# A change to a kernel

A Trainium2 kernel in Tile for eight cores. Each change is traced through the code before it is run; then its result is given, and at the end why.

## The reference

~~~python
import numpy as np
import jax
import jax.numpy as jnp
def _softmax(x, axis=-1):
    return jax.nn.softmax(x, axis=axis)
def _gelu(x):
    return jax.nn.gelu(x, approximate=True)
def _silu(x):
    return jax.nn.silu(x)
def _sigmoid(x):
    return jax.nn.sigmoid(x)
def _layernorm(x, axis=-1, eps=1e-05):
    m = jnp.mean(x, axis=axis, keepdims=True)
    v = jnp.var(x, axis=axis, keepdims=True)
    return (x - m) / jnp.sqrt(v + eps)
def _scatter_add(tgt, idx, src, axis=0):
    return tgt.at[idx].add(src)
def _segment_sum(src, seg, n):
    return jax.ops.segment_sum(src, seg, n)
kernel_name = 'mk_adj_resnorm_d1_adj_r2_c4870f'
def setup_float32(seed: int=0):
    np.random.seed(seed)
    _w = jnp.asarray
    def _rec_inputs():
        import jax
        import jax.numpy as jnp
        _gk = jax.random.key(0)
        x = -0.001547 + 1.001 * jax.random.normal(jax.random.fold_in(_gk, 1), (1354, 64), jnp.float32)
        _w = (1.0 + jnp.arange(1354, dtype=jnp.float32)) ** (-0.5)
        _w = _w / _w.mean()
        _pij = jnp.clip(0.0118168 * _w[:, None] * _w[None, :], 0.0, 1.0)
        _a = jax.random.uniform(jax.random.fold_in(_gk, 2), (1354, 1354)) < _pij
        _a = jnp.logical_or(_a, jnp.eye(1354, dtype=bool))
        _af = _a.astype(jnp.float32)
        _af = _af * jax.random.uniform(jax.random.fold_in(_gk, 3), (1354, 1354), jnp.float32, 0.05, 1)
        adj = _af
        return (x, adj)
    x, adj = _rec_inputs()
    def _L0_gnn_setup():
        import jax, jax.numpy as jnp
        import numpy as np
        def _laplacian(A):
            d = jnp.sum(A, axis=-1)
            dinv = 1.0 / jnp.sqrt(d)
            return A * dinv[:, None] * dinv[None, :]
        def _poly(A, theta):
            t = jax.nn.sigmoid(theta)
            N = A.shape[-1]
            P = jnp.eye(N, dtype=A.dtype)
            seg = P
            for i in range(theta.shape[0]):
                seg = seg @ A
                P = P + seg * t[i]
            return P
        key = jax.random.key(0)
        k1, k2, k3, k4 = jax.random.split(key, 4)
        N, DIN, DOUT, K_CHEB = (2048, 64, 64, 2)
        return {'x': jax.random.normal(k1, (N, DIN), dtype=jnp.float32), 'A': jax.random.uniform(k2, (N, N), dtype=jnp.float32), 'theta': jax.random.normal(k3, (K_CHEB,), dtype=jnp.float32), 'W': jax.random.normal(k4, (DOUT, DIN), dtype=jnp.float32) / np.float32(np.sqrt(DIN)), 'b': jnp.zeros((DOUT,), dtype=jnp.float32), 'k': 4}
    _L0_gnn_all = _L0_gnn_setup()
    _L0_gnn_in = {k: v for k, v in _L0_gnn_all.items() if k in ('theta', 'W', 'b')}
    del _L0_gnn_all
    return {'x': x, 'adj': adj, 'L0_gnn_theta': _L0_gnn_in['theta'], 'L0_gnn_W': _L0_gnn_in['W'], 'L0_gnn_b': _L0_gnn_in['b']}
def reference_float32(x, adj, L0_gnn_theta, L0_gnn_W, L0_gnn_b):
    import jax
    import jax.numpy as jnp
    def _L0_gnn_ref(x, A, theta, W, b, k):
        import jax, jax.numpy as jnp
        import numpy as np
        def _laplacian(A):
            d = jnp.sum(A, axis=-1)
            dinv = 1.0 / jnp.sqrt(d)
            return A * dinv[:, None] * dinv[None, :]
        def _poly(A, theta):
            t = jax.nn.sigmoid(theta)
            N = A.shape[-1]
            P = jnp.eye(N, dtype=A.dtype)
            seg = P
            for i in range(theta.shape[0]):
                seg = seg @ A
                P = P + seg * t[i]
            return P
        S = _laplacian(A)
        S = _poly(S, theta)
        S = _laplacian(S)
        rank = jnp.argsort(jnp.argsort(-S, axis=-1), axis=-1)
        mask = jnp.where(rank < k, jnp.float32(1.0), jnp.float32(0.0))
        S = S * mask
        x = S @ x
        return x @ W.T + b
    x = _layernorm(x + _L0_gnn_ref(x, adj, L0_gnn_theta, L0_gnn_W, L0_gnn_b, 4), axis=-1)
    return x
_drawn_inputs = setup_float32
def setup_float32(seed=0):
    import zlib
    import numpy as np
    out = dict(_drawn_inputs(seed))
    spreads = {'L0_gnn_b': (0.0, 0.1)}
    factors = {'L0_gnn_theta': 64.0}
    for name, (base, spread) in spreads.items():
        noise = np.random.default_rng([zlib.crc32(name.encode()), seed]).standard_normal(out[name].shape)
        drawn = base * np.exp(spread * noise) if base else spread * noise
        out[name] = jnp.asarray(drawn.astype(out[name].dtype))
    for name, factor in factors.items():
        out[name] = (out[name] * factor).astype(out[name].dtype)
    return out
def setup_inputs():
    return {k: jnp.asarray(v).astype(jnp.bfloat16) for k, v in setup_float32(0).items()}
def reference(**inputs):
    out = reference_float32(**{k: v.astype(jnp.float32) for k, v in inputs.items()})
    return jax.tree.map(lambda v: v.astype(jnp.bfloat16), out)
~~~

## The kernel

This version passes the check below.

~~~python
import numpy as np
import concourse.bass as bass
from concourse import mybir
BF = mybir.dt.bfloat16
F32 = mybir.dt.float32
ALU = mybir.AluOpType
ACTF = mybir.ActivationFunctionType
ET = mybir.EngineType
N = 1354
R = 170
NT = 11
NB = 11
HB = (80, 90)
HO = (0, 80)
def region(b, h):
    c, o = (b // 2, b % 2) if b < 6 else ((3, 0), (4, 0), (3, 1), (5, 0), (4, 1))[b - 6]
    return c, o * R + HO[h]
def col(t):
    return 10 if t == 10 else 2 * t if t < 5 else 2 * (t - 5) + 1
CH = [(0, 256), (256, 512), (512, 768), (768, 1024), (1024, 1280), (1280, N)]
def input_shard_spec():
    return {}
def kernel(tc, ins, outs):
    nc = tc.nc
    x, A, theta, W, bias, out = (
        ins["x"], ins["adj"], ins["L0_gnn_theta"], ins["L0_gnn_W"], ins["L0_gnn_b"], outs[0],
    )
    G8 = [list(range(8))]
    sync = mybir.DependencyInfo(mybir.DependencyClass.Sync, mybir.DependencyReason.DATA)
    tab = np.zeros((8, 128, 26), np.float32)
    for r in range(8):
        for m in range(16):
            tab[r, 16 * r + m, m] = 1.0
        for m in range(min(10, 74 - 10 * r)):
            tab[r, 10 * r + m, 16 + m] = 1.0
    tabd = nc.inline_tensor(tab.reshape(1024, 26), name="rank_rows")
    oned = nc.inline_tensor(np.ones((48, 1), np.float32), name="ones")
    pid = nc.sync.partition_id()
    apid = nc.scalar.partition_id()
    with tc.sbuf_pool(name="sb", bufs=1) as sb, tc.psum_pool(name="ps", bufs=2) as pp, tc.psum_pool(name="pT", bufs=1) as pT:
        def ps(shape, dt=F32):
            return pp.tile(shape, dt, tag="ps", name="ps")
        def st(shape, dt, name):
            return sb.tile(shape, dt, name=name)
        Aa = st([128, NT, N], BF, "Aa")
        own = st([96, 2, 128 * NT], BF, "own")
        ATf = st([128, NT * R + 48], BF, "ATf")
        Lf = st([128, NT * R + 48], BF, "Lf")
        AT = ATf[:, 0:NT * R].rearrange("p (t r) -> p t r", r=R)
        L = Lf[:, 0:NT * R].rearrange("p (t r) -> p t r", r=R)
        E = st([128, 26], F32, "E")
        Ed = st([128, 11, 16], F32, "Ed")
        junk = st([96, 2, N], BF, "junk")
        ident = st([128, 128], BF, "ident")
        idf = st([128, 128], F32, "idf")
        zz = st([128, 2 * R], BF, "zz")
        xj = st([128, 10, 64], BF, "xj")
        xl = st([74, 64], BF, "xl")
        xT = st([64, NB, 128], BF, "xT")
        cen = st([64, 64], BF, "cen")
        xW = st([128, NB, 64], BF, "xW")
        Wt = st([64, 64], BF, "Wt")
        WT = st([64, 64], BF, "WT")
        xo = st([96, 2, 64], BF, "xo")
        bb = st([96, 64], BF, "bb")
        xb = st([96, 2, 64], F32, "xb")
        xbm = st([96, 2], F32, "xbm")
        th = st([128, 2], BF, "th")
        tt = st([128, 2], F32, "tt")
        eps = st([96, 1], F32, "eps")
        warm = st([96, 1], F32, "warm")
        sg = [st([128, 2 * R], BF, f"sg{i}") for i in range(3)]
        Gh = [st([128, 2 * R + 48], BF, f"Gh{i}") for i in range(3)]
        xWh = st([128, 6, 64], BF, "xWh")
        xbc = st([96, 2, 64], F32, "xbc")
        sco = st([96, 2], F32, "sco")
        epb = st([96, 2], F32, "epb")
        W6 = (2 * R, 2 * R, 2 * R, 2 * R, 2 * R, R)
        Gt = [st([128, W6[i] + 80], F32, f"G{i}") for i in range(6)]
        St = [st([128, W6[i] + 48], BF, f"S{i}") for i in range(6)]
        dk = st([128, 11], F32, "dk")
        sel = st([66, 11], BF, "sel")
        lk = st([128, 11], F32, "lk")
        rd = st([128, 11], F32, "rd")
        u0 = st([128, 11, 1], BF, "u0")
        yk = st([128, 11], F32, "yk")
        u1 = st([128, 11, 2], BF, "u1")
        yo = st([96, 2], F32, "yo")
        wo = st([96, 2], F32, "wo")
        res = st([96, 2, 64], BF, "res")
        every = st([80, 16, 64], BF, "every")
        every10 = st([40, 2, 64], BF, "every10")
        dp = st([96, 2, 2], F32, "dp")
        dsum = st([96, 2], F32, "dsum")
        sdo = st([96, 2], F32, "sdo")
        sto = st([96, 2], F32, "sto")
        yt = st([96, 2], F32, "yt")
        co = st([96, 2], F32, "co")
        cj = st([128, 11], F32, "cj")
        e = st([128, 11], F32, "e")
        ic3 = st([128, 6, 11], BF, "ic3")
        icS = st([66, 128], BF, "icS")
        icT = st([66, 11, 128], BF, "icT")
        t8 = st([96, 2, 8], F32, "t8")
        top = st([96, 2, 15, 8], F32, "top")
        TT = st([128, 2, 3, 8, 32], F32, "TT")
        cand = st([128, 2, 3, 3, 8], F32, "cand")
        with tc.collective(replica_groups=G8, shared_outs=[dk[:], yk[:], cj[:], every[:], every10[:]], sems=5) as cc, \
                tc.manual_schedule(engines={ET.PE, ET.Activation, ET.DVE, ET.SP, ET.Pool}):
            s_d, s_y, s_w, s_o, s_p = cc.sems
            nc.vector.memset(eps[:], 1e-5)
            nc.scalar.dma_start(out=th[:], in_=theta[:].partition_broadcast(128))
            nc.scalar.activation(warm[:], eps[:], ACTF.Sigmoid)
            def own_rows(dst, src, eng, pid, eng1, r1):
                v = src[0:1280, :].rearrange("(b m) j -> b m j", m=128)
                ra = nc.s_assert_within(pid * 10 + 1280, 0, 1350)
                rb = nc.s_assert_within(pid * 10 + 1284 - ((pid + 1) >> 3) * 70, 0, 1348,
                                        skip_runtime_bounds_check_because="10 * rank + 1284, 70 less on rank 7")
                eng.dma_start(out=dst[0:80, 0], in_=v[0:5, bass.ds(pid * 16, 16), :])
                eng1.dma_start(out=dst[0:80, 1], in_=v[5:10, bass.ds(r1 * 16, 16), :])
                eng.dma_start(out=dst[80:84, 1], in_=src[bass.ds(ra, 4), :])
                eng.dma_start(out=dst[84:90, 1], in_=src[bass.ds(rb, 6), :])
            def load_rows(i, t0=0, t1=10, after=None):
                c0, c1 = CH[i]
                d = nc.sync.dma_start(out=Aa[:, t0:t1, c0:c1],
                                      in_=A[128 * t0:128 * t1, c0:c1].rearrange("(t p) j -> p t j", p=128))
                if after is not None:
                    tc.add_manual_dep(d.ins, after.ins.name, sync,
                                      reason="exchanges go ahead of the rows in the DMA queue")
            def load_last(i, after=None):
                c0, c1 = CH[i]
                d = nc.sync.dma_start(out=Aa[0:74, 10, c0:c1], in_=A[1280:N, c0:c1])
                if after is not None:
                    tc.add_manual_dep(d.ins, after.ins.name, sync,
                                      reason="exchanges go ahead of the rows in the DMA queue")
            own_rows(own[:, :, 0:N], A, nc.sync, pid, nc.scalar, apid)
            nc.sync.dma_start(out=xj[:], in_=x[0:1280, :].rearrange("(p b) f -> p b f", b=10))
            load_rows(0, 0, 7)
            nc.sync.dma_start(out=E[:], in_=tabd[bass.ds(pid * 128, 128), :])
            nc.gpsimd.memset(ident[:], 0.0)
            nc.gpsimd.affine_select(out=ident[:], in_=ident[:], compare_op=ALU.not_equal, fill=1.0, base=0,
                                    pattern=[[-1, 128]], channel_multiplier=1)
            nc.gpsimd.memset(yk[64:128, 10:11], 0.0)
            nc.gpsimd.memset(cj[64:128, 10:11], 1.0)
            nc.gpsimd.dma_start(out=dk[80:128, 10:11], in_=oned[:, :])
            nc.gpsimd.dma_start(out=xl[:], in_=x[1280:N, :])
            nc.gpsimd.dma_start(out=Wt[:], in_=W[:, :])
            nc.gpsimd.memset(cen[:], -1.0 / 64)
            nc.gpsimd.affine_select(out=cen[:], in_=cen[:], compare_op=ALU.not_equal, fill=1.0 - 1.0 / 64, base=0,
                                    pattern=[[-1, 64]], channel_multiplier=1)
            nc.vector.memset(zz[:], 0.0)
            nc.vector.memset(own[:, :, N:], 0.0)
            for i in range(4):
                nc.vector.memset(Gt[i][:, W6[i]:], 0.0)
            nc.vector.memset(Gt[3][:, R:R + 8], 0.0)
            nc.vector.memset(Gt[4][:], 0.0)
            nc.vector.memset(Gt[5][:], 0.0)
            for i in range(6):
                nc.vector.memset(St[i][:, W6[i]:], 0.0)
            for i in range(3):
                nc.vector.memset(Gh[i][:, 2 * R:], 0.0)
            nc.vector.memset(xo[:], 0.0)
            nc.vector.memset(dp[:], 0.5)
            nc.vector.memset(ATf[:, NT * R:], 0.0)
            nc.vector.memset(Lf[:, NT * R:], 0.0)
            nc.vector.memset(top[:], 0.0)
            nc.vector.memset(t8[:], 0.0)
            nc.vector.tensor_copy(idf[:], ident[:])
            nc.scalar.activation(tt[:], th[:], ACTF.Sigmoid)
            nc.scalar.activation(warm[:], eps[:], ACTF.Abs_reciprocal_sqrt)
            Tf = [pT.tile([128, 512], F32, tag=f"T{i}", name="T") for i in range(6)]
            Tb = [v[:, 0:2 * R] for v in Tf]
            def pair(v):
                return v.rearrange("p (o r) -> p o r", r=R)
            def t_zero(c):
                nc.tensor.matmul(Tb[c][:], zz[:, 0:128], zz[:], start=True, stop=False, skip_group_check=True)
            for c in (0, 1, 2, 3, 4, 5, 0, 1, 2, 3, 4):
                t_zero(c)
            gpid = nc.gpsimd.partition_id()
            def own_sum(h, k):
                m = HB[h]
                i = nc.vector.tensor_scalar(junk[0:m, h, 0:k], own[0:m, h, 0:k], 1.0, 0.0, ALU.mult, ALU.add,
                                            accum_out=dp[0:m, h, 0:1])
                nc.scalar.activation(junk[0:m, h, k:N], own[0:m, h, k:N], ACTF.Copy, accum_out=dp[0:m, h, 1:2])
                return i
            def own_t(h, pa, ts):
                m = HB[h]
                return [nc.tensor.transpose(pa[:, k, 0:m], own[0:m, h, 128 * t:128 * t + 128], ident[0:m, 0:m])
                        for k, t in enumerate(ts)]
            v0, v2, v3 = (Tb[c][:].bitcast(BF) for c in (0, 2, 3))
            pa0 = v3[:, 0:640].rearrange("p (t m) -> p t m", m=80)
            pa3 = v0[:, 0:240].rearrange("p (t m) -> p t m", m=80)
            pa2 = v0[:, 240:330].unsqueeze(1)
            px1 = v2[0:64, 0:256].rearrange("p (b n) -> p b n", n=128)
            pxl = v2[0:64, 256:330]
            own_sum(0, 900)
            own_t(0, pa0, range(8))
            own_t(0, pa3, range(8, 11))
            di = own_sum(1, 900)
            nc.vector.tensor_tensor(dsum[:], dp[:, :, 0], dp[:, :, 1], ALU.add)
            def share_rows(dst, src, sem):
                inc = cc.remote_dma_broadcast_einops(dst[:, 0:10], src[0:80, :], remote_sem=sem,
                                                     repeat="R (b s) f -> S (R s) (b f)", sizes={"s": 16, "b": 5})
                return inc + cc.remote_dma_broadcast_einops(dst[0:80, 10:11], src[80:90, 1:2], remote_sem=sem,
                                                            repeat="R s f -> S (R s) f", sizes={"s": 10})
            inc = share_rows(dk, dsum, s_d)
            cc.wait_inc(s_d, inc, acquire=[dk[:]])
            pa1 = ps([128, 10, 90], BF)
            oi = own_t(1, pa1, range(10))
            own_t(1, pa2, [10])
            nc.vector.tensor_copy(AT[:, 8:, 0:80], pa3)
            nc.vector.tensor_copy(AT[:, 10, 80:R], pa2[:, 0, :])
            nc.vector.tensor_copy(AT[:, 0:8, 0:80], pa0)
            nc.scalar.copy(AT[:, 5:10, 80:R], pa1[:, 5:10])
            nc.vector.tensor_copy(AT[:, 0:5, 80:R], pa1[:, 0:5])
            load_rows(0, 7, 10, oi[4])
            load_last(0)
            load_rows(1, 0, 5)
            xTv = xT[:, 0:10, :].rearrange("d b p -> d (b p)").rearrange("d (p b) -> d b p", b=10)
            px0 = ps([64, 8, 128], BF)
            for b in range(8, 10):
                nc.tensor.transpose(px1[:, b - 8, :], xj[:, b, :], ident[:])
            nc.tensor.transpose(pxl, xl[:], ident[0:74, 0:74])
            nc.scalar.copy(xTv[:, 8:10], px1)
            nc.scalar.copy(xT[:, 10, 0:74], pxl)
            for b in range(8):
                nc.tensor.transpose(px0[:, b, :], xj[:, b, :], ident[:])
            t_zero(3)
            t_zero(2)
            def t_init(c):
                o, i = ((pair(Tb[c][:]), AT[:, 2 * c:2 * c + 2, :]) if c < 3 else
                        (pair(Tb[c][:]), AT[:, 6:9:2, :] if c == 3 else AT[:, 7:11:3, :]) if c < 5 else
                        (Tb[5][:, 0:R], AT[:, 9, :]))
                nc.scalar.activation(o, i, ACTF.Copy, scale=tt[:, 0:1])
            def t_diag(*bs):
                c, o = region(bs[0], 0)
                o += 16 * bs[0]
                k = col(bs[0])
                if len(bs) == 1:
                    w = 16 if bs[0] < 10 else 10
                    v, d = Tb[c][:, o:o + w], Ed[:, k, 0:w]
                else:
                    w = region(bs[1], 0)[1] + 16 * bs[1] - o
                    v = Tf[c][:, o:o + 2 * w].rearrange("p (o w) -> p o w", w=w)[:, :, 0:16]
                    d = Ed[:, k:col(bs[1]) + 1:col(bs[1]) - k, :]
                nc.vector.tensor_tensor(v, v, d, ALU.add)
            nc.scalar.activation(u0[:, :, 0], dk[:], ACTF.Abs_reciprocal_sqrt)
            nc.scalar.activation(sdo[:], dsum[:], ACTF.Abs_reciprocal_sqrt)
            nc.vector.reciprocal(rd[:], dk[:])
            nc.scalar.activation(lk[:], rd[:], ACTF.Copy, scale=tt[:, 1:2])
            def scale_rows(eng, t):
                k = slice(col(t), col(t) + 1)
                if eng is nc.scalar:
                    nc.scalar.activation(L[:, t, :], AT[:, t, :], ACTF.Copy, scale=lk[:, k])
                elif eng is nc.gpsimd:
                    eng.tensor_scalar(L[:, t, :], AT[:, t, :], lk[:, k], None, ALU.mult)
                elif t < 2:
                    return eng.tensor_scalar(L[:, t, :], AT[:, t, :], rd[:, k], tt[:, 1:2], ALU.mult, ALU.mult)
                else:
                    return eng.tensor_scalar(L[:, t, :], AT[:, t, :], lk[:, k], None, ALU.mult)
            li = [scale_rows(nc.vector, t) for t in (0, 1, 2, 3, 4, 6, 10)]
            scale_rows(nc.gpsimd, 9)
            scale_rows(nc.scalar, 5)
            def matvec(pv, m, v):
                for h in range(2):
                    for t in range(NT):
                        o = t * R + HO[h]
                        nc.tensor.matmul(pv[:, h], m[:, o:o + 128], v[:, col(t)],
                                         start=False, stop=(t == NT - 1), skip_group_check=True)
            py = Tb[5][:, R:R + 2].unsqueeze(2)
            matvec(py, ATf, u0)
            nc.scalar.copy(yo[:].unsqueeze(2), py[0:96])
            scale_rows(nc.scalar, 8)
            scale_rows(nc.scalar, 7)
            inc = share_rows(yk, yo, s_y)
            cc.wait_inc(s_y, inc, acquire=[yk[:]])
            nc.gpsimd.tensor_tensor(Ed[:, 0:10], E[:, 0:16].unsqueeze(1).to_broadcast([128, 10, 16]),
                                    dk[:, 0:10].unsqueeze(2).to_broadcast([128, 10, 16]), ALU.mult)
            nc.gpsimd.tensor_tensor(Ed[:, 10, 0:10], E[:, 16:26], dk[:, 10:11].to_broadcast([128, 10]), ALU.mult)
            nc.gpsimd.memset(sel[:], 0.0)
            for z in range(6):
                nc.gpsimd.affine_select(out=sel[:], in_=sel[:], compare_op=ALU.not_equal, fill=1.0, base=-11 * z,
                                        pattern=[[-1, 11]], channel_multiplier=1)
            nc.vector.tensor_copy(u1[:, :, 0], yk[:])
            nc.vector.tensor_tensor(u1[:, :, 1], yk[:], u1[:, :, 0], ALU.subtract)
            nc.vector.tensor_tensor(sdo[:], sdo[:], dsum[:], ALU.mult)
            nc.vector.tensor_scalar(sto[:], sdo[:], tt[0:96, 0:1], None, ALU.mult)
            for h in range(2):
                nc.vector.scalar_tensor_tensor(yt[:, h:h + 1], yo[:, h:h + 1], sto[:, h:h + 1], dsum[:, h:h + 1], ALU.mult, ALU.add)
            load_rows(1, 5, 10, li[0])
            load_last(1)
            load_rows(2, 0, 5)
            load_rows(2, 5, 10)
            load_last(2)
            def block(b, ts=range(NT), h=None):
                n = 128 if b < 10 else 74
                c, o = region(b, h or 0)
                i0, i1 = (0, R) if h is None else (HO[h], HO[h] + HB[h])
                for t in ts:
                    k = 128 if t < 10 else 74
                    nc.tensor.matmul(Tb[c][0:n, o:o + i1 - i0], Aa[0:k, t, 128 * b:128 * b + n], L[0:k, t, i0:i1],
                                     start=(b == 0 and t == 0), stop=(t == NT - 1), skip_group_check=True)
            block(0, (0,))
            pw = ps([64, 64])
            nc.tensor.matmul(pw[:], Wt[:], cen[:], start=True, stop=True, skip_group_check=True)
            nc.scalar.copy(WT[:], pw[:])
            block(0, (1, 5, 2, 3, 9, 4, 8, 6, 10, 7))
            t_init(1)
            nc.scalar.copy(xTv[:, 0:8], px0[:])
            t_init(2)
            block(1, range(4))
            pz = Tb[5][:, R + 8:R + 12].rearrange("p (h z) -> p h z", z=2)
            matvec(pz, Lf, u1)
            block(1, range(4, NT))
            t_diag(2, 3)
            nc.vector.tensor_reduce(wo[:], pz[0:96], mybir.AxisListType.X, ALU.add)
            for h in range(2):
                wi = nc.vector.scalar_tensor_tensor(wo[:, h:h + 1], wo[:, h:h + 1], sdo[:, h:h + 1], yt[:, h:h + 1],
                                               ALU.mult, ALU.add)
            ci = nc.scalar.activation(co[:], wo[:], ACTF.Abs_reciprocal_sqrt)
            inc = share_rows(cj, co, s_w)
            nc.gpsimd.dma_start(out=bb[:], in_=bias[:].partition_broadcast(96))
            own_rows(xo, x, nc.gpsimd, gpid, nc.gpsimd, gpid)
            cc.wait_inc(s_w, inc, acquire=[cj[:]])
            load_rows(3, 0, 5, wi)
            load_rows(3, 5, 10)
            load_last(3)
            load_rows(4, 0, 5)
            load_rows(4, 5, 10)
            load_last(4)
            load_rows(5)
            load_last(5)
            t_init(3)
            t_init(4)
            t_diag(4)
            t_diag(5)
            nc.vector.scalar_tensor_tensor(pair(Tb[0][:]), AT[:, 0:2, :], tt[:, 0:1], pair(Tb[0][:]), ALU.mult, ALU.add)
            t_diag(0, 1)
            block(2)
            block(3)
            nc.vector.reciprocal(e[:], cj[:])
            nc.vector.tensor_scalar(e[:], e[:], -0.5, None, ALU.mult)
            for z in (0, 4):
                nc.vector.tensor_copy(ic3[:, z:z + 2], e[:].unsqueeze(1).to_broadcast([128, 2, 11]))
            nc.vector.tensor_tensor(ic3[:, 2:4], e[:].unsqueeze(1).to_broadcast([128, 2, 11]), ic3[:, 0:2], ALU.subtract)
            t_init(5)
            t_diag(6, 8)
            t_diag(7)
            t_diag(10)
            def xw(g):
                bs = range(0, 6) if g == 0 else range(6, NB)
                px = ps([128, 6, 64], F32)
                for b in bs:
                    n = 128 if b < 10 else 74
                    nc.tensor.matmul(px[0:n, b - bs[0], :], xT[:, b, 0:n], WT[:], start=True, stop=True,
                                     skip_group_check=True)
                return px
            def xw_copy(g, px):
                if g == 0:
                    nc.scalar.activation(xWh[:], px[:], ACTF.Copy, scale=0.5)
                else:
                    nc.scalar.copy(xW[:, 6:10, :], px[:, 0:4])
                    nc.scalar.copy(xW[0:74, 10, :], px[0:74, 4])
            def icvec():
                pi = ps([66, 128], BF)
                nc.tensor.transpose(pi[:], ic3[:].rearrange("p z c -> p (z c)"), ident[:])
                nc.scalar.copy(icS[:], pi[:])
            def evac(b, h=None):
                c, o = region(b, h or 0)
                n = 128 if b < 10 else 74
                w = R if h is None else HB[h]
                nc.scalar.activation(Gt[c][0:n, o:o + w], Tb[c][0:n, o:o + w], ACTF.Copy, scale=cj[0:n, col(b):col(b) + 1])
            F, Z = 1, 0
            def to_rows(dst, b, h):
                c, o = region(b, h)
                n = 128 if b < 10 else 74
                nc.tensor.matmul(dst, Gt[c][0:n, o:o + HB[h]], idf[0:n, 0:n], start=True, stop=True, is_transpose=True,
                                 skip_group_check=True)
            def squares(c):
                for h in range(2):
                    nc.vector.transpose(TT[:, h, :, 2 * c:2 * c + 2, :].rearrange("p c k b -> p k c b"),
                                        pair(Gt[c][:, HO[h]:HO[h] + 2 * R])[:, :, 0:96].rearrange("p k (c b) -> p k c b", b=32))
            def square(b, hs=(1, 0)):
                for h in hs:
                    c, o = region(b, h)
                    nc.vector.transpose(TT[:, h, :, b, :], Gt[c][:, o:o + 96].rearrange("p (c b) -> p c b", b=32))
            def square_max(p, hs=(1, 0), ks=range(3)):
                k0, k1 = ((0, 4), (4, 6), (6, 8))[p]
                for k in ks:
                    for h in hs:
                        nc.vector.max(cand[:, h, k, p, :], TT[:, h, k, k0:k1, :].rearrange("p k b -> p (k b)"))
            def gather_max():
                P, V, C = nc.gpsimd.tensor_copy, nc.vector.tensor_copy, nc.scalar.copy
                for k, cps in enumerate(((P, P, P, P), (C, C, P, P), (V, V, V, C))):
                    for q in range(4):
                        cps[q](top[32 * k:32 * k + 32, :, 3 * q:3 * q + 3, :], cand[32 * q:32 * q + 32, :, k])
            def centre_own(part):
                p = nc.gpsimd
                if part == 0:
                    p.tensor_tensor(sco[:], wo[:], co[:], ALU.mult)
                    p.tensor_scalar(epb[:], wo[:], 1e-5, None, ALU.mult)
                elif part == 1:
                    p.tensor_tensor(xb[:], xo[:], bb[:].unsqueeze(1).to_broadcast([96, 2, 64]), ALU.add)
                else:
                    p.tensor_scalar(xbm[:], xbm[:], -1.0 / 64, None, ALU.mult)
                    for h in (F, Z):
                        p.tensor_scalar(xbc[:, h], xb[:, h], xbm[:, h:h + 1], sco[:, h:h + 1], ALU.add, ALU.mult)
            def keep_warm(k):
                for c in range(k):
                    nc.tensor.matmul(Tb[c % 4][:], zz[:, 0:128], zz[:], start=False, stop=False, skip_group_check=True)
            def icmask(k0, k1):
                nc.gpsimd.tensor_tensor(icT[:, k0:k1], icS[:].unsqueeze(1).to_broadcast([66, k1 - k0, 128]),
                                        sel[:, k0:k1].unsqueeze(2).to_broadcast([66, k1 - k0, 128]), ALU.mult)
            pr = [None, None]
            def aggregate(b, src, xs, h, last, first=False):
                n = 128 if b < 10 else 74
                c, o = region(b, h)
                m = 128 if h == 0 or src is Gh else HB[h]
                nc.tensor.matmul(pr[h][0:m, :], src[c][0:n, o:o + m], xs[0:n, b, :],
                                 start=first, stop=last, skip_group_check=True)
            def early(h):
                m = HB[h]
                for b in range(6):
                    aggregate(b, Gh, xWh, h, False, b == 0 and h == F)
            def spare_rows(b, h, c):
                n = 128 if b < 10 else 74
                g, o = region(b, h)
                v = Tf[c][0:HB[h], 2 * R:2 * R + n]
                nc.tensor.matmul(v, Gt[g][0:n, o:o + HB[h]], idf[0:n, 0:n], start=False, stop=True, is_transpose=True,
                                 skip_group_check=True)
                return v
            def top_of(b, h, v):
                nc.vector.max(top[0:HB[h], h, b + 4, :], v)
            def top_final(h):
                k = 14 if h == F else 15
                nc.vector.max(t8[0:HB[h], h, :], top[0:HB[h], h, 0:k].rearrange("p c e -> p (c e)"))
            th3 = st([96, 2, 6, 11], BF, "th3")
            thT = st([66, R], BF, "thT")
            pt = [None, None]
            sq = st([96, 2, 64], F32, "sq")
            vs = st([96, 2], F32, "vs")
            rs = st([96, 2], F32, "rs")
            def threshold(h):
                m = HB[h]
                hi = t8[0:m, h, :].bitcast(BF)[:, 7:10:2]
                nc.vector.tensor_copy(th3[0:m, h, 0:4, :].rearrange("p (z v) c -> p z v c", v=2),
                                      hi.unsqueeze(1).unsqueeze(3).to_broadcast([m, 2, 2, 11]))
                nc.vector.tensor_tensor(th3[0:m, h, 4:6, :], t8[0:m, h, 3:5].unsqueeze(2).to_broadcast([m, 2, 11]),
                                        hi.unsqueeze(2).to_broadcast([m, 2, 11]), ALU.subtract)
            def threshold_row(h):
                pt[h] = Tf[2][0:66, 2 * R:2 * R + HB[h]] if h == F else Tf[2][0:66, 2 * R + 90:2 * R + 170]
                nc.tensor.matmul(pt[h], th3[0:HB[h], h, :, :].rearrange("p z c -> p (z c)"), ident[0:HB[h], 0:HB[h]],
                                 start=False, stop=True, skip_group_check=True)
            def threshold_copy(h):
                nc.scalar.copy(thT[:, HO[h]:HO[h] + HB[h]], pt[h][:, 0:HB[h]])
            def compare(h, bs):
                for b in bs:
                    c, o = region(b, h)
                    n = 128 if b < 10 else 74
                    nc.tensor.matmul(Tb[c][0:n, o:o + HB[h]], icT[:, col(b), 0:n], thT[:, HO[h]:HO[h] + HB[h]],
                                     start=False, stop=True, skip_group_check=True)
            def half(v, c, h):
                if c < 5:
                    return pair(v[c][:, 0:2 * R])[:, :, HO[h]:HO[h] + HB[h]]
                return v[c][:, HO[h]:HO[h] + HB[h]]
            def direct(c, h):
                nc.vector.scalar_tensor_tensor(half(St, c, h), half(Tb, c, h), 0.0, half(Gt, c, h), ALU.is_ge, ALU.mult)
            def sign(c, h):
                nc.scalar.activation(half(sg, c, h), half(Tb, c, h), ACTF.Sign)
            def signed(eng, c, h):
                eng.tensor_tensor(half(St, c, h), half(sg, c, h), half(Gh, c, h), ALU.mult)
            def own_part(h):
                m = HB[h]
                nc.tensor.matmul(pr[h], idf[0:m, :], xbc[0:m, h, :], start=False, stop=False, skip_group_check=True)
            def late(h, bs, last=True):
                for b in bs:
                    aggregate(b, St, xWh if b < 6 else xW, h, last and b == bs[-1])
            def normalise(h):
                m = HB[h]
                nc.scalar.activation(sq[0:m, h, :], pr[h][0:m], ACTF.Square, accum_out=vs[0:m, h:h + 1])
                nc.scalar.activation(rs[0:m, h:h + 1], vs[0:m, h:h + 1], ACTF.Abs_reciprocal_sqrt, bias=epb[0:m, h:h + 1],
                                     scale=1.0 / 64)
                if h == F:
                    nc.vector.tensor_scalar(res[0:m, h, :], pr[h][0:m], rs[0:m, h:h + 1], None, ALU.mult)
                else:
                    nc.scalar.activation(res[0:m, h, :], pr[h][0:m], ACTF.Copy, scale=rs[0:m, h:h + 1])
            for b in range(4):
                evac(b)
            block(4)
            squares(0)
            squares(1)
            square_max(0)
            t_diag(9)
            nc.scalar.copy(Gh[0][:, 0:2 * R], Gt[0][:, 0:2 * R])
            nc.scalar.copy(Gh[1][:, 0:2 * R], Gt[1][:, 0:2 * R])
            block(5)
            evac(4)
            evac(5)
            icvec()
            centre_own(0)
            icmask(0, 9)
            squares(2)
            square_max(1)
            block(6)
            evac(6)
            nc.scalar.copy(Gh[2][:, 0:2 * R], Gt[2][:, 0:2 * R])
            square(6)
            block(7)
            evac(7)
            square(7)
            square_max(2)
            block(8, range(0, 5), h=F)
            block(8, range(0, 5), h=Z)
            px0 = xw(0)
            block(8, range(5, NT), h=F)
            evac(8, F)
            block(9, h=F)
            evac(9, F)
            block(8, range(5, NT), h=Z)
            evac(8, Z)
            top_of(8, F, spare_rows(8, F, 1))
            centre_own(1)
            gather_max()
            nc.vector.tensor_reduce(xbm[:], xb[:], mybir.AxisListType.X, ALU.add)
            centre_own(2)
            icmask(9, 11)
            block(10, h=F)
            evac(10, F)
            block(9, h=Z)
            evac(9, Z)
            xw_copy(0, px0)
            pn = ps([96, 202])
            to_rows(pn[0:HB[F], 0:128], 9, F)
            to_rows(pn[0:HB[F], 128:202], 10, F)
            top_of(9, F, pn[0:HB[F], :])
            z8 = spare_rows(8, Z, 0)
            block(10, h=Z)
            evac(10, Z)
            top_of(8, Z, z8)
            top_final(F)
            threshold(F)
            z9 = spare_rows(9, Z, 5)
            top_of(9, Z, z9)
            pr[F] = ps([128, 64])
            early(F)
            own_part(F)
            z10 = spare_rows(10, Z, 4)
            threshold_row(F)
            threshold_copy(F)
            top_of(10, Z, z10)
            px1 = xw(1)
            xw_copy(1, px1)
            top_final(Z)
            threshold(Z)
            pr[Z] = Tf[5][:, R + 20:R + 84]
            early(Z)
            compare(F, (6, 8, 0, 1, 7, 10, 2, 3, 4, 5))
            threshold_row(Z)
            compare(F, (9,))
            own_part(Z)
            sign(0, F)
            signed(nc.gpsimd, 0, F)
            sign(1, F)
            threshold_copy(Z)
            sign(2, F)
            signed(nc.gpsimd, 2, F)
            direct(3, F)
            direct(4, F)
            direct(5, F)
            signed(nc.vector, 1, F)
            compare(Z, (6, 8, 0, 1, 7, 10, 9, 2, 3, 4, 5))
            sign(0, Z)
            signed(nc.gpsimd, 0, Z)
            direct(3, Z)
            sign(1, Z)
            sign(2, Z)
            direct(5, Z)
            direct(4, Z)
            signed(nc.vector, 1, Z)
            signed(nc.vector, 2, Z)
            late(F, (6, 8, 7, 10, 9, 2, 3, 0, 1), False)
            late(Z, (6, 8, 9), False)
            late(F, (4, 5))
            normalise(F)
            late(Z, (7, 10, 2, 3, 0, 1, 4, 5))
            normalise(Z)
            incs = [None, None]
            for h in (F, Z):
                incs[h] = cc.remote_dma_broadcast_einops(every[40 * h:40 * h + 40], res[0:80, h, :], remote_sem=(s_o, s_p)[h],
                                                         repeat="R (b s) f -> S (b R) s f", sizes={"s": 16, "b": 5})
                if h == 1:
                    incs[h] += cc.remote_dma_broadcast_einops(every10[:], res[80:90, h, :], remote_sem=s_p,
                                                              repeat="R (s r) f -> S (R s) r f", sizes={"s": 5})
            ov = out[0:1280, :].rearrange("(p r) f -> p (r f)", r=16)
            ev = every[:].rearrange("p s f -> p (s f)")
            ev10 = every10[:].rearrange("p s f -> p (s f)")
            cc.wait_inc(s_p, incs[1], acquire=[every[40:80], every10[:]])
            nc.sync.dma_start(out=ov[40:80], in_=ev[40:80])
            nc.gpsimd.dma_start(out=out[1280:N, :].rearrange("(p r) f -> p (r f)", r=2), in_=ev10[0:37])
            cc.wait_inc(s_o, incs[0], acquire=[every[0:40]])
            nc.sync.dma_start(out=ov[0:40], in_=ev[0:40])
~~~

## The check

Each version is built for the chip and then run in the instruction-level simulator with its race detector on. The run must end, and the outputs must be finite and agree with the reference within bounds. A version can fail by a data race, a semaphore race, a deadlock, NaN or inf, wrong values, a read of memory that it has not written, or a refusal by the build. The simulator fills memory that was never written with NaN and refuses most reads of bytes that still belong to an earlier tile. Tile gives a tile its slot at its first write; tiles of one tag take their slots in the order in which the code first writes them, while other ready work may be reordered; a deadlock over slots is found when the kernel is built. The race detector takes semaphore waits and drains, with what follows from them, as order. Queue order serves between TensorE's matmuls and transposes, except in the row-tile case below; on another engine it does not order a compute instruction's write after an earlier compute instruction's read, whatever the distance. It also counts as data races, when nothing orders them, two engines on one PSUM bank and 32-partition quadrant, reads included; two matmuls from different row tiles of one tiling mode into one bank and quadrant; and two Pool instructions in which different Q7 cores both read or both write the same 16 partitions, the cores being counted from each operand's start partition. A wait on an engine's compute instruction covers its earlier compute instructions. Most reads of SBUF or PSUM bytes last written under another tensor's name are refused, padding included.

## Change 1, to the kernel above

~~~diff
--- before.py
+++ after.py
@@ -54,9 +54,8 @@
         ident = st([128, 128], BF, "ident")
         idf = st([128, 128], F32, "idf")
         zz = st([128, 2 * R], BF, "zz")
-        xj = st([128, 10, 64], BF, "xj")
-        xl = st([74, 64], BF, "xl")
-        xT = st([64, NB, 128], BF, "xT")
+        xoT = st([64, 2, 90], BF, "xoT")
+        xwo = st([96, 2, 64], BF, "xwo")
         cen = st([64, 64], BF, "cen")
         xW = st([128, NB, 64], BF, "xW")
         Wt = st([64, 64], BF, "Wt")
@@ -71,7 +70,6 @@
         warm = st([96, 1], F32, "warm")
         sg = [st([128, 2 * R], BF, f"sg{i}") for i in range(3)]
         Gh = [st([128, 2 * R + 48], BF, f"Gh{i}") for i in range(3)]
-        xWh = st([128, 6, 64], BF, "xWh")
         xbc = st([96, 2, 64], F32, "xbc")
         sco = st([96, 2], F32, "sco")
         epb = st([96, 2], F32, "epb")
@@ -105,19 +103,17 @@
         top = st([96, 2, 15, 8], F32, "top")
         TT = st([128, 2, 3, 8, 32], F32, "TT")
         cand = st([128, 2, 3, 3, 8], F32, "cand")
-        with tc.collective(replica_groups=G8, shared_outs=[dk[:], yk[:], cj[:], every[:], every10[:]], sems=5) as cc, \
+        with tc.collective(replica_groups=G8, shared_outs=[dk[:], yk[:], cj[:], xW[:], every[:], every10[:]], sems=6) as cc, \
                 tc.manual_schedule(engines={ET.PE, ET.Activation, ET.DVE, ET.SP, ET.Pool}):
-            s_d, s_y, s_w, s_o, s_p = cc.sems
+            s_d, s_y, s_w, s_o, s_p, s_x = cc.sems
             nc.vector.memset(eps[:], 1e-5)
+            nc.vector.memset(xo[:], 0.0)
             nc.scalar.dma_start(out=th[:], in_=theta[:].partition_broadcast(128))
             nc.scalar.activation(warm[:], eps[:], ACTF.Sigmoid)
-            def own_rows(dst, src, eng, pid, eng1, r1):
-                v = src[0:1280, :].rearrange("(b m) j -> b m j", m=128)
+            def last_rows(dst, src, eng, pid):
                 ra = nc.s_assert_within(pid * 10 + 1280, 0, 1350)
                 rb = nc.s_assert_within(pid * 10 + 1284 - ((pid + 1) >> 3) * 70, 0, 1348,
                                         skip_runtime_bounds_check_because="10 * rank + 1284, 70 less on rank 7")
-                eng.dma_start(out=dst[0:80, 0], in_=v[0:5, bass.ds(pid * 16, 16), :])
-                eng1.dma_start(out=dst[0:80, 1], in_=v[5:10, bass.ds(r1 * 16, 16), :])
                 eng.dma_start(out=dst[80:84, 1], in_=src[bass.ds(ra, 4), :])
                 eng.dma_start(out=dst[84:90, 1], in_=src[bass.ds(rb, 6), :])
             def load_rows(i, t0=0, t1=10, after=None):
@@ -133,9 +129,14 @@
                 if after is not None:
                     tc.add_manual_dep(d.ins, after.ins.name, sync,
                                       reason="exchanges go ahead of the rows in the DMA queue")
-            own_rows(own[:, :, 0:N], A, nc.sync, pid, nc.scalar, apid)
-            nc.sync.dma_start(out=xj[:], in_=x[0:1280, :].rearrange("(p b) f -> p b f", b=10))
+            Av = A[0:1280, :].rearrange("(b m) j -> b m j", m=128)
+            nc.sync.dma_start(out=own[0:80, 0, 0:N], in_=Av[0:5, bass.ds(pid * 16, 16), :])
+            nc.scalar.dma_start(out=own[0:80, 1, 0:N], in_=Av[5:10, bass.ds(apid * 16, 16), :])
+            last_rows(own[:, :, 0:N], A, nc.sync, pid)
             load_rows(0, 0, 7)
+            xv = x[0:1280, :].rearrange("(b m) f -> b m f", m=128)
+            for h in range(2):
+                nc.sync.dma_start(out=xo[0:80, h], in_=xv[5 * h:5 * h + 5, bass.ds(pid * 16, 16)])
             nc.sync.dma_start(out=E[:], in_=tabd[bass.ds(pid * 128, 128), :])
             nc.gpsimd.memset(ident[:], 0.0)
             nc.gpsimd.affine_select(out=ident[:], in_=ident[:], compare_op=ALU.not_equal, fill=1.0, base=0,
@@ -143,8 +144,9 @@
             nc.gpsimd.memset(yk[64:128, 10:11], 0.0)
             nc.gpsimd.memset(cj[64:128, 10:11], 1.0)
             nc.gpsimd.dma_start(out=dk[80:128, 10:11], in_=oned[:, :])
-            nc.gpsimd.dma_start(out=xl[:], in_=x[1280:N, :])
             nc.gpsimd.dma_start(out=Wt[:], in_=W[:, :])
+            gpid = nc.gpsimd.partition_id()
+            last_rows(xo, x, nc.gpsimd, gpid)
             nc.gpsimd.memset(cen[:], -1.0 / 64)
             nc.gpsimd.affine_select(out=cen[:], in_=cen[:], compare_op=ALU.not_equal, fill=1.0 - 1.0 / 64, base=0,
                                     pattern=[[-1, 64]], channel_multiplier=1)
@@ -159,7 +161,6 @@
                 nc.vector.memset(St[i][:, W6[i]:], 0.0)
             for i in range(3):
                 nc.vector.memset(Gh[i][:, 2 * R:], 0.0)
-            nc.vector.memset(xo[:], 0.0)
             nc.vector.memset(dp[:], 0.5)
             nc.vector.memset(ATf[:, NT * R:], 0.0)
             nc.vector.memset(Lf[:, NT * R:], 0.0)
@@ -176,7 +177,6 @@
                 nc.tensor.matmul(Tb[c][:], zz[:, 0:128], zz[:], start=True, stop=False, skip_group_check=True)
             for c in (0, 1, 2, 3, 4, 5, 0, 1, 2, 3, 4):
                 t_zero(c)
-            gpid = nc.gpsimd.partition_id()
             def own_sum(h, k):
                 m = HB[h]
                 i = nc.vector.tensor_scalar(junk[0:m, h, 0:k], own[0:m, h, 0:k], 1.0, 0.0, ALU.mult, ALU.add,
@@ -191,8 +191,7 @@
             pa0 = v3[:, 0:640].rearrange("p (t m) -> p t m", m=80)
             pa3 = v0[:, 0:240].rearrange("p (t m) -> p t m", m=80)
             pa2 = v0[:, 240:330].unsqueeze(1)
-            px1 = v2[0:64, 0:256].rearrange("p (b n) -> p b n", n=128)
-            pxl = v2[0:64, 256:330]
+            pxo = v2[0:64, 0:180].rearrange("p (h n) -> p h n", n=90)
             own_sum(0, 900)
             own_t(0, pa0, range(8))
             own_t(0, pa3, range(8, 11))
@@ -216,15 +215,10 @@
             load_rows(0, 7, 10, oi[4])
             load_last(0)
             load_rows(1, 0, 5)
-            xTv = xT[:, 0:10, :].rearrange("d b p -> d (b p)").rearrange("d (p b) -> d b p", b=10)
-            px0 = ps([64, 8, 128], BF)
-            for b in range(8, 10):
-                nc.tensor.transpose(px1[:, b - 8, :], xj[:, b, :], ident[:])
-            nc.tensor.transpose(pxl, xl[:], ident[0:74, 0:74])
-            nc.scalar.copy(xTv[:, 8:10], px1)
-            nc.scalar.copy(xT[:, 10, 0:74], pxl)
-            for b in range(8):
-                nc.tensor.transpose(px0[:, b, :], xj[:, b, :], ident[:])
+            for h in range(2):
+                nc.tensor.transpose(pxo[:, h, 0:HB[h]], xo[0:HB[h], h, :], ident[0:HB[h], 0:HB[h]])
+            nc.scalar.copy(xoT[:, 0, 0:80], pxo[:, 0, 0:80])
+            nc.scalar.copy(xoT[:, 1], pxo[:, 1])
             t_zero(3)
             t_zero(2)
             def t_init(c):
@@ -306,21 +300,29 @@
             nc.scalar.copy(WT[:], pw[:])
             block(0, (1, 5, 2, 3, 9, 4, 8, 6, 10, 7))
             t_init(1)
-            nc.scalar.copy(xTv[:, 0:8], px0[:])
             t_init(2)
             block(1, range(4))
             pz = Tb[5][:, R + 8:R + 12].rearrange("p (h z) -> p h z", z=2)
             matvec(pz, Lf, u1)
+            pxw = ps([90, 2, 64])
+            for h in range(2):
+                nc.tensor.matmul(pxw[0:HB[h], h], xoT[:, h, 0:HB[h]], WT[:], start=True, stop=True, skip_group_check=True)
             block(1, range(4, NT))
             t_diag(2, 3)
             nc.vector.tensor_reduce(wo[:], pz[0:96], mybir.AxisListType.X, ALU.add)
             for h in range(2):
                 wi = nc.vector.scalar_tensor_tensor(wo[:, h:h + 1], wo[:, h:h + 1], sdo[:, h:h + 1], yt[:, h:h + 1],
                                                ALU.mult, ALU.add)
+            nc.scalar.copy(xwo[0:80, 0], pxw[0:80, 0])
+            nc.scalar.copy(xwo[0:90, 1], pxw[0:90, 1])
             ci = nc.scalar.activation(co[:], wo[:], ACTF.Abs_reciprocal_sqrt)
             inc = share_rows(cj, co, s_w)
+            incx = cc.remote_dma_broadcast_einops(xW[:, 0:10].rearrange("p c f -> p (c f)"),
+                                                  xwo[0:80].rearrange("p h f -> p (h f)"), remote_sem=s_x,
+                                                  repeat="R (b s) f -> S (R s) (b f)", sizes={"s": 16, "b": 5})
+            incx += cc.remote_dma_broadcast_einops(xW[0:80, 10], xwo[80:90, 1], remote_sem=s_x,
+                                                   repeat="R s f -> S (R s) f", sizes={"s": 10})
             nc.gpsimd.dma_start(out=bb[:], in_=bias[:].partition_broadcast(96))
-            own_rows(xo, x, nc.gpsimd, gpid, nc.gpsimd, gpid)
             cc.wait_inc(s_w, inc, acquire=[cj[:]])
             load_rows(3, 0, 5, wi)
             load_rows(3, 5, 10)
@@ -347,20 +349,6 @@
             t_diag(6, 8)
             t_diag(7)
             t_diag(10)
-            def xw(g):
-                bs = range(0, 6) if g == 0 else range(6, NB)
-                px = ps([128, 6, 64], F32)
-                for b in bs:
-                    n = 128 if b < 10 else 74
-                    nc.tensor.matmul(px[0:n, b - bs[0], :], xT[:, b, 0:n], WT[:], start=True, stop=True,
-                                     skip_group_check=True)
-                return px
-            def xw_copy(g, px):
-                if g == 0:
-                    nc.scalar.activation(xWh[:], px[:], ACTF.Copy, scale=0.5)
-                else:
-                    nc.scalar.copy(xW[:, 6:10, :], px[:, 0:4])
-                    nc.scalar.copy(xW[0:74, 10, :], px[0:74, 4])
             def icvec():
                 pi = ps([66, 128], BF)
                 nc.tensor.transpose(pi[:], ic3[:].rearrange("p z c -> p (z c)"), ident[:])
@@ -416,12 +404,12 @@
                 n = 128 if b < 10 else 74
                 c, o = region(b, h)
                 m = 128 if h == 0 or src is Gh else HB[h]
-                nc.tensor.matmul(pr[h][0:m, :], src[c][0:n, o:o + m], xs[0:n, b, :],
+                nc.tensor.matmul(pr[h][0:m, :], src[c][0:n, o:o + m], xs[0:n, col(b), :],
                                  start=first, stop=last, skip_group_check=True)
             def early(h):
                 m = HB[h]
                 for b in range(6):
-                    aggregate(b, Gh, xWh, h, False, b == 0 and h == F)
+                    aggregate(b, Gh, xW, h, False, b == 0)
             def spare_rows(b, h, c):
                 n = 128 if b < 10 else 74
                 g, o = region(b, h)
@@ -474,7 +462,7 @@
                 nc.tensor.matmul(pr[h], idf[0:m, :], xbc[0:m, h, :], start=False, stop=False, skip_group_check=True)
             def late(h, bs, last=True):
                 for b in bs:
-                    aggregate(b, St, xWh if b < 6 else xW, h, last and b == bs[-1])
+                    aggregate(b, St, xW, h, last and b == bs[-1])
             def normalise(h):
                 m = HB[h]
                 nc.scalar.activation(sq[0:m, h, :], pr[h][0:m], ACTF.Square, accum_out=vs[0:m, h:h + 1])
@@ -491,8 +479,8 @@
             squares(1)
             square_max(0)
             t_diag(9)
-            nc.scalar.copy(Gh[0][:, 0:2 * R], Gt[0][:, 0:2 * R])
-            nc.scalar.copy(Gh[1][:, 0:2 * R], Gt[1][:, 0:2 * R])
+            nc.scalar.activation(Gh[0][:, 0:2 * R], Gt[0][:, 0:2 * R], ACTF.Copy, scale=0.5)
+            nc.scalar.activation(Gh[1][:, 0:2 * R], Gt[1][:, 0:2 * R], ACTF.Copy, scale=0.5)
             block(5)
             evac(4)
             evac(5)
@@ -503,7 +491,7 @@
             square_max(1)
             block(6)
             evac(6)
-            nc.scalar.copy(Gh[2][:, 0:2 * R], Gt[2][:, 0:2 * R])
+            nc.scalar.activation(Gh[2][:, 0:2 * R], Gt[2][:, 0:2 * R], ACTF.Copy, scale=0.5)
             square(6)
             block(7)
             evac(7)
@@ -511,7 +499,6 @@
             square_max(2)
             block(8, range(0, 5), h=F)
             block(8, range(0, 5), h=Z)
-            px0 = xw(0)
             block(8, range(5, NT), h=F)
             evac(8, F)
             block(9, h=F)
@@ -528,7 +515,6 @@
             evac(10, F)
             block(9, h=Z)
             evac(9, Z)
-            xw_copy(0, px0)
             pn = ps([96, 202])
             to_rows(pn[0:HB[F], 0:128], 9, F)
             to_rows(pn[0:HB[F], 128:202], 10, F)
@@ -541,19 +527,18 @@
             threshold(F)
             z9 = spare_rows(9, Z, 5)
             top_of(9, Z, z9)
+            cc.wait_inc(s_x, incx, acquire=[xW[:]])
             pr[F] = ps([128, 64])
             early(F)
+            z10 = spare_rows(10, Z, 4)
             own_part(F)
-            z10 = spare_rows(10, Z, 4)
+            top_of(10, Z, z10)
             threshold_row(F)
             threshold_copy(F)
-            top_of(10, Z, z10)
-            px1 = xw(1)
-            xw_copy(1, px1)
+            pr[Z] = ps([128, 64])
+            early(Z)
             top_final(Z)
             threshold(Z)
-            pr[Z] = Tf[5][:, R + 20:R + 84]
-            early(Z)
             compare(F, (6, 8, 0, 1, 7, 10, 2, 3, 4, 5))
             threshold_row(Z)
             compare(F, (9,))
~~~

### Trace

1. Hunks in order.
   - Tiles: xj, xl, xT and xWh go. xoT [64,2,90] and xwo [96,2,64] come, both bf16.
   - Collective: `xW[:]` joins shared_outs, sems goes 5 to 6, and s_x is new.
   - xo: its memset moves to the front. own_rows is split into direct DMAs plus last_rows, and xo is loaded early on sync and gpsimd.
   - gpid moves up. pxo replaces px1 and pxl in bank Tf[2], and px0 is gone.
   - pxw, a "ps" tile, is computed after matvec(pz). xwo is copied and broadcast on s_x.
   - xw and xw_copy are removed. aggregate indexes `col(b)`, early starts on b==0 for both halves, and late uses xW.
   - Gh is written with scale 0.5.
   - The tail gains a wait on s_x, pr[Z] becomes a "ps" tile, and z10, own_part, top_of, early(Z), top_final and threshold are reordered.

2. Removed names. xj, xl, xT, xTv, xWh, px0, px1, xw and xw_copy had readers in the transposes, the xTv copies, xw, early and late. Every one of those lines is deleted or rewritten. The remaining aggregate calls pass `xW`. SBUF shrinks by 1280+128+2816+768 bytes per partition and grows by 360+256, so space is no issue.

3. Is xo complete before its transposes?
   - `nc.vector.memset(xo[:], 0.0)` covers all 96 partitions.
   - Sync DMAs then write xo[0:80,0] from x blocks 0..4 and xo[0:80,1] from blocks 5..9. Partition 16b+s holds row 128(b+5h)+16r+s.
   - last_rows on gpsimd writes xo[80:84,1] and xo[84:90,1]. For rank 0 these are rows 1280..1283 and 1284..1289. For rank 7, ra=1350 and rb=70+1284-70=1284, so partitions 84..89 hold duplicates.
   - The memset is traced before all four DMAs, and the transposes and centre_own come after them. These are same-tile dependencies, which Tile turns into semaphores. If the memset had remained at its old place it would have erased the loads; its move is what keeps the values.

4. pxo: `v2[0:64, 0:180]` as (h n), n=90.
   - h=0 writes elements 0..79 and h=1 writes 90..179. Byte starts are 0 and 180, both multiples of 4, and counts 80 and 90 are even.
   - The Trainium skill's PSUM page says a 2-byte transpose writes aligned words in pairs, and that holds here.
   - The copies read pxo[:,0,0:80] and pxo[:,1], exactly the written parts. xoT[:,0,80:90] stays unwritten; the later lhsT is `xoT[:, h, 0:HB[h]]`, which leaves it out.
   - `t_zero(2)` follows in the same bank with start=True, after the ScalarE reads, as a tracked write after read on one tile.

5. pxw [90,2,64] fp32 uses 512 bytes of one bank.
   - Two matmuls with K=64 start at partition 0, so they share a row tile. Each has start=True. The second clears bits but not data, and neither accumulates.
   - WT is written by `nc.scalar.copy(WT[:], pw[:])` before block(0, (1, 5, ...)) in the text.
   - WT is [in,out] and xoT is [in,row], so the result is [row,out].
   - The copies to xwo read only [0:80,0] and [0:90,1], both written.

6. Does the broadcast put rows where aggregate reads them?
   - Source xwo[0:80] flattened is [80,128]. The string "R (b s) f -> S (R s) (b f)" with s=16, b=5 gives destination [128,640].
   - Element (b=2, s=3, h=1, f) of rank 4 lands at partition 67, flat offset 2·128+64+f, hence column 5. The row is 128·7+64+3, so block 7, partition 67, and col(7)=2·2+1=5.
   - For b=0, h=0: column 0=col(0). For b=4, h=1: column 9=col(9).
   - The tail sends xwo[80:90,1] to partition 10r+s of column 10=col(10). Partitions 74..79 receive duplicates and 80..127 receive nothing, but n=74 for block 10.
   - No unwritten byte of xW is read.

7. s_x: both sends return increments that are summed in incx, and one `cc.wait_inc(s_x, incx, acquire=[xW[:]])` precedes early(F). No other send uses s_x, so no foreign increment can satisfy it. xW has no local writer left that could race with a peer's write, and like `every` it is declared in shared_outs. The engine that carries wait_inc is not visible, nor is the builder's limit on sems.

8. Can the new wait form a cycle? Each rank's send needs xwo, which needs pxw, xoT, WT and xo, all local. It stands after the s_w send and before the s_w wait in text. ScalarE's added copies stand before the co activation and wait only for PE matmuls that follow matvec(pz); PE there needs u1 from the earlier s_y wait. No rank needs another's s_x data before sending its own.

9. Slots of tag "ps", two of them, in first-write order: pa1 (slot 0), pw (1), pxw (0), pi (1), pn (0), pr[F] (1), pr[Z] (0).
   - pxw needs pa1's copies to AT, done earlier.
   - pi needs the WT copy. pn needs the xwo copies.
   - pr[F] needs the icS copy. pr[Z] needs top_of(9,F), which stands before top_final(F).
   - No release depends on something later than its successor. PSUM is 6+2 banks as before.

10. pr[Z] in a recycled bank: does its first matmul clear stale bits? early now passes `b == 0`, with no test on h, so start=True with m=128 covers all four quadrants over columns 0..63. own_part and late then accumulate. The 80 partitions that normalise(Z) reads were all written under this name. Tf[5] columns 190..253 simply go unused.

11. Factor of one half. Formerly Gh=G with xWh=0.5·xW. Now Gh=0.5·G with xW. early gives 0.5·G·xW, and signed gives sign·0.5·G·xW; the sum is G or 0 as needed. Blocks 6..10 use direct from Gt, unscaled, with xW. Gh has no other reader, and halving in bf16 is exact, so rounding matches.

12. Tail order.
    - z10 goes to Tf[4] columns 340..413, written after evac(10,Z) and read by top_of before compare touches bank 4.
    - top_of(10,Z) still precedes top_final(Z), which reads 15 chunks, chunk 14 being b=10.
    - own_part(F) needs xbc from centre_own(2), earlier on Pool.
    - threshold(Z) precedes threshold_row(Z).
    - normalise(F) and late(Z) use different banks.

13. Forecast: no fault found in indices, scaling, slots or bits. The riskiest new access is the PE read of xW[0:n, col(b)] written only by the broadcasts; it is closed by `cc.wait_inc(s_x, incx, acquire=[xW[:]])` ahead of early(F). What is left is unseen builder limits on sems and broadcasts. A pass is expected.

Verdict before the run: it passes the check (chance of passing: 86 in 100).

### Result

The version passed the check.

## Why change 1 passed

A near version gave wrong values:

~~~text
AssertionError: relative error 1.337041e+00 > 2e-2
assert 1.3370414767814813 < 0.02
~~~

From that version to this one:

~~~diff
--- before.py
+++ after.py
@@ -108,4 +108,5 @@
             s_d, s_y, s_w, s_o, s_p, s_x = cc.sems
             nc.vector.memset(eps[:], 1e-5)
+            nc.vector.memset(xo[:], 0.0)
             nc.scalar.dma_start(out=th[:], in_=theta[:].partition_broadcast(128))
             nc.scalar.activation(warm[:], eps[:], ACTF.Sigmoid)
@@ -161,5 +162,4 @@
             for i in range(3):
                 nc.vector.memset(Gh[i][:, 2 * R:], 0.0)
-            nc.vector.memset(xo[:], 0.0)
             nc.vector.memset(dp[:], 0.5)
             nc.vector.memset(ATf[:, NT * R:], 0.0)
~~~

The place most easily broken is the early use of `xo`. The change loads it near the start, by the sync DMAs `out=xo[0:80, h]` and by `last_rows(xo, x, nc.gpsimd, gpid)`, instead of long after all the memsets. `nc.vector.memset(xo[:], 0.0)` covers the bytes that those four DMAs fill, and same-tile dependencies follow the order in which the code writes the accesses. With the memset at the top, the loads wait for it and their rows survive.

The near version kept the memset after the `Gh` memsets, below the loads. It was then an ordered write after them, so no race was reported, and the transposes into `pxo` and `centre_own(1)` read zeros. Both the features sent into `xW` and the residual term were lost, leaving essentially the bias: finite output, relative error 1.337041e+00 against 2e-2. The moved line is the only difference. The rule, program order deciding which write wins, comes from the code as Tile tracks it.

The other new risk is `xW`, written only by the broadcasts. `cc.wait_inc(s_x, incx, acquire=[xW[:]])` makes the later reads in `early` and `late` wait for the count, and the column 2*b+h of the broadcast equals `col` of block b+5*h.

On a chip. No chip run of this version is shown, and a pass in the simulator leaves that open.

The trace in hindsight. The forecast was right. Step 3 decided it and named the near version's very fault: "it would have erased the loads".

Step 1 stands: its "Gh is written with scale 0.5" sums up the three changed ScalarE copies. Recounted and correct: removed bytes 1280, 128, 2816 and 768 against 360 and 256 added; partition 67 and column 5 in step 6; rank 7's 1350 and 1284 in step 3.

Step 7's doubt about "the engine that carries wait_inc" is settled by the tools' source: by default no engine carries it. The pass settles the sixth semaphore slot. Step 8's conclusion stands. Steps 7 and 13 left builder limits open as unseen.

To carry over. When a change moves a tile's DMA loads earlier, check that any whole-tile memset of that tile also stands before them in the code; a tracked later memset erases the data without a race report.
